# A change to a kernel

A Trainium2 kernel in Tile. Each change is traced through the code before it is run; then its result is given, and at the end why.

## The inputs

From the reference program:

~~~python
kernel_name = 'mk_adaln_d1_jaxref_r8_e7a46e'
~~~

The reference program's inputs, by name, type and shape:

~~~text
L0_attn_x: float32 [4, 512, 256]
L0_attn_wq: float32 [2048, 256]
L0_attn_wk: float32 [2048, 256]
L0_attn_wv: float32 [2048, 256]
L0_attn_wo: float32 [256, 2048]
L0_attn_q_norm_w: float32 [128]
L0_attn_k_norm_w: float32 [128]
L0_attn_rope_cos: float32 [256, 64]
L0_attn_rope_sin: float32 [256, 64]
L0_ffn_gate_weight: float32 [64, 256]
L0_ffn_Wg: float32 [64, 176, 256]
L0_ffn_Wu: float32 [64, 176, 256]
L0_ffn_Wd: float32 [64, 256, 176]
L0_ffn_Sg: float32 [352, 256]
L0_ffn_Su: float32 [352, 256]
L0_ffn_Sd: float32 [256, 352]
L0_c: float32 [4, 256]
L0_wmod: float32 [256, 1536]
~~~

## The kernel

This version passes the check below.

~~~python
from contextlib import ExitStack
import concourse.bass as bass
import concourse.tile as tile
from concourse import mybir
from concourse._compat import with_exitstack
from concourse.masks import make_identity, make_upper_triangular
F32 = mybir.dt.float32
I32 = mybir.dt.int32
U32 = mybir.dt.uint32
AF = mybir.ActivationFunctionType
ALU = mybir.AluOpType
AX = mybir.AxisListType
PSUM = bass.MemoryType.PSUM
DRAM = bass.MemoryType.DRAM
P = 128
B, T, D = 4, 512, 256
NT = B * T
KC = D // P
NI = T // P
H, HD = 16, 128
HG = 4
NG = H // HG
SOFTCAP = 50.0
EPS_RMS = 1e-6
EPS_LN = 1e-5
E, M, CAP, TOPK = 64, 176, 96, 6
EG, TOPG = 8, 3
EPG = E // EG
MC, MP = 2, 88
MS = 352
MS_CHUNKS = [(0, 128), (128, 128), (256, 96)]
GA, SB, CB, GB = 0, 1, 2, 3
@with_exitstack
def adaln_attention_moe(ctx: ExitStack, tc: tile.TileContext, x, wq, wk, wv, wo, qkw, rope,
                        gate, wgu, wd, sgu, sd, c, wmod, out):
    nc = tc.nc
    const = ctx.enter_context(tc.tile_pool(name="const", bufs=1))
    psum = ctx.enter_context(tc.tile_pool(name="psum", bufs=2, space=PSUM))
    dram = ctx.enter_context(tc.tile_pool(name="dram", bufs=1, space=DRAM))
    def bank(tag):
        return psum.tile([P, 512], F32, tag=tag, name=f"ps_{tag}")
    h2_d = dram.tile([NT, D], F32, name="h2_d")
    y_d = dram.tile([E * CAP, D], F32, name="y_d")
    ident = const.tile([P, P], F32, name="ident")
    make_identity(nc, ident)
    ones = const.tile([P, P], F32, name="ones")
    nc.gpsimd.memset(ones, 1.0)
    tri = const.tile([P, P], F32, name="tri")
    make_upper_triangular(nc, tri, val=1.0, diag=False)
    mhalf = const.tile([P, 2 * HG], F32, name="mhalf")
    nc.gpsimd.memset(mhalf, -0.5)
    before = const.tile([P, EG, EG], F32, name="before")
    nc.gpsimd.memset(before, 1.0)
    nc.gpsimd.affine_select(out=before, in_=before, pattern=[[1, EG], [-1, EG]], compare_op=ALU.is_gt,
                            fill=0.0, base=0, channel_multiplier=0)
    def iota(shape, start, step, name):
        t = const.tile(shape, F32, name=name)
        nc.gpsimd.iota(t, pattern=[[step, shape[1]]], base=start, channel_multiplier=0,
                       allow_small_or_imprecise_dtypes=True)
        return t
    expert_id = iota([P, E], 0, 1, "expert_id")
    expert_base = iota([P, E], 0, CAP, "expert_base")
    from_end = iota([E, T], NT, -1, "from_end")
    from_start = iota([E, T], 1, 1, "from_start")
    x_sb = const.tile([P, B * NI, D], F32, name="x_sb")
    hT = const.tile([P, KC, NT], F32, name="hT")
    mods = const.tile([P, B, 4, D], F32, name="mods")
    saT = const.tile([P, KC, B], F32, name="saT")
    caT = const.tile([P, KC, B], F32, name="caT")
    g_qk = const.tile([P, H], F32, name="g_qk")
    gate_sb = const.tile([P, KC, E], F32, name="gate_sb")
    cum = const.tile([P, B * NI + 1, E], F32, name="cum")
    key = const.tile([E, NT], F32, name="key")
    lasts = const.tile([E, B], F32, name="lasts")
    w_tok = const.tile([P, B * NI, 8], F32, name="w_tok")
    slot_tok = const.tile([P, B * NI, TOPK], I32, name="slot_tok")
    def load_x(b):
        nc.sync.dma_start(out=x_sb[:, b * NI:(b + 1) * NI, :], in_=x[b].rearrange("(i p) d -> p i d", p=P))
    load_x(0)
    nc.gpsimd.memset(cum[:, 0, :], 0.0)
    def modulation():
        with tc.tile_pool(name="mod", bufs=1) as mp:
            c_sb = mp.tile([P, KC, B], F32, name="c_sb")
            nc.scalar.dma_start(out=c_sb, in_=c)
            wm = mp.tile([P, KC, 6 * D], F32, name="wm")
            nc.scalar.dma_start(out=wm, in_=wmod)
            qkw_sb = mp.tile([P, 2], F32, name="qkw_sb")
            nc.scalar.dma_start(out=qkw_sb, in_=qkw)
            rope_sb = mp.tile([P, 2, H], F32, name="rope_sb")
            nc.scalar.dma_start(out=rope_sb, in_=rope)
            nc.scalar.dma_start(out=gate_sb, in_=gate)
            sil = mp.tile([P, KC, B], F32, name="sil")
            nc.scalar.activation(sil, c_sb, AF.Exp, scale=-1.0)
            nc.vector.tensor_scalar(sil, sil, 1.0, None, ALU.add)
            nc.vector.reciprocal(sil, sil)
            nc.vector.tensor_mul(sil, sil, c_sb)
            silb = mp.tile([P, KC, B, P], F32, name="silb")
            nc.vector.tensor_copy(silb, sil.unsqueeze(3).to_broadcast([P, KC, B, P]))
            ps = bank("mm")
            for j in range(4):
                for k in range(KC):
                    nc.tensor.matmul(ps[:, j * B:(j + 1) * B], wm[:, k, j * P:(j + 1) * P], sil[:, k, :],
                                     start=(k == 0), stop=(k == KC - 1))
            psv = ps[:, :4 * B].rearrange("p (j b) -> p j b", b=B)
            nc.vector.tensor_copy(saT, psv[:, 0:2, :])
            nc.vector.tensor_scalar(caT, psv[:, 2:4, :], 1.0, None, ALU.add)
            for b in range(B):
                for n in range(2):
                    ps = bank("mm")
                    for k in range(KC):
                        nc.tensor.matmul(ps, silb[:, k, b, :], wm[:, k, (1 + n) * 512:(2 + n) * 512],
                                         start=(k == 0), stop=(k == KC - 1))
                    nc.scalar.copy(mods[:, b, 2 * n:2 * n + 2, :], ps.rearrange("p (j d) -> p j d", d=D))
            nc.vector.tensor_scalar(mods[:, :, CB, :], mods[:, :, CB, :], 1.0, None, ALU.add)
            for j in (GA, GB):
                g = mods[:, :, j, :]
                a = mp.tile([P, B, D], F32, tag="gabs", name="gabs")
                s = mp.tile([P, B, D], F32, tag="gsign", name="gsign")
                nc.vector.scalar_tensor_tensor(a, g, -1.0, g, ALU.mult, ALU.max)
                nc.vector.tensor_scalar(a, a, 0.25, None, ALU.max)
                nc.vector.tensor_scalar(s, g, 0.0, 2.0, ALU.is_ge, ALU.mult)
                nc.vector.scalar_tensor_tensor(g, s, -1.0, a, ALU.add, ALU.mult)
            sq = mp.tile([P, 2, H], F32, name="rope_sq")
            nc.vector.tensor_mul(sq, rope_sb, rope_sb)
            nc.vector.tensor_add(g_qk, sq[:, 0, :], sq[:, 1, :])
            nc.vector.tensor_scalar(g_qk, g_qk, qkw_sb[:, 0:1], qkw_sb[:, 1:2], ALU.mult, ALU.mult)
    def rsqrt(pool, src, scale, eps, n, name):
        v = pool.tile([P, n], F32, tag=f"{name}v", name=f"{name}v")
        r = pool.tile([P, n], F32, tag=f"{name}r", name=f"{name}r")
        nc.gpsimd.tensor_scalar(v, src, scale, eps, ALU.mult, ALU.add)
        nc.gpsimd.tensor_tensor(r, v, mhalf[:, :n], ALU.pow)
        return r
    def layernorm(pool, b):
        st = pool.tile([P, NI, 6], F32, tag="st", name="st")
        mv = pool.tile([P, NI, 2], F32, tag="mv", name="mv")
        for i in range(NI):
            nc.vector.bn_stats(st[:, i, :], x_sb[:, b * NI + i, :])
            nc.vector.bn_aggr(mv[:, i, :], st[:, i, :])
        r = rsqrt(pool, mv[:, :, 1], 1.0, EPS_LN, NI, "ln")
        xn = pool.tile([P, NI, D], F32, tag="xn", name="xn")
        for i in range(NI):
            nc.vector.tensor_scalar(xn[:, i, :], x_sb[:, b * NI + i, :], mv[:, i, 0:1], r[:, i:i + 1],
                                    ALU.subtract, ALU.mult)
        return xn
    def transposed(src, k):
        ps = bank("tr")
        for i in range(NI):
            nc.tensor.transpose(ps[:, i * P:(i + 1) * P], src[:, i, k * P:(k + 1) * P], ident)
        return ps
    with ExitStack() as att:
        wp = att.enter_context(tc.tile_pool(name="w_att", bufs=2))
        ln = att.enter_context(tc.tile_pool(name="ln", bufs=1))
        tokp = att.enter_context(tc.tile_pool(name="tok", bufs=2))
        qkp = att.enter_context(tc.tile_pool(name="qk", bufs=2))
        vp = att.enter_context(tc.tile_pool(name="v", bufs=1))
        esp = att.enter_context(tc.tile_pool(name="es", bufs=2))
        smp = att.enter_context(tc.tile_pool(name="small", bufs=4))
        def load_group(g):
            w = {}
            for name, src in (("q", wq), ("k", wk), ("v", wv), ("o", wo)):
                w[name] = wp.tile(list(src.shape[1:]), F32, tag=f"w{name}", name=f"w{name}")
                nc.sync.dma_start(out=w[name], in_=src[g])
            return w
        weights = {0: load_group(0)}
        for b in range(1, B):
            load_x(b)
        modulation()
        rt = att.enter_context(tc.tile_pool(name="route", bufs=1))
        avp = att.enter_context(tc.tile_pool(name="av", bufs=2))
        v_tiles = []
        for n in range(2):
            t = vp.tile([P, NI, HG, HD + 1], F32, name=f"v_{n}")
            nc.gpsimd.memset(t[:, :, :, HD:HD + 1], 1.0)
            v_tiles.append(t)
        steps = [(g, b) for g in range(NG) for b in range(B)]
        qkT = {}
        def project(n, i):
            g, b = steps[n]
            if i == 0:
                qkT[n] = [qkp.tile([P, HG, T], F32, tag=f"{name}T", name=f"{name}T") for name in "qk"]
                if b == 0 and g + 1 < NG:
                    weights[g + 1] = load_group(g + 1)
                if g == 0:
                    xn = layernorm(ln, b)
                    for k in range(KC):
                        nc.vector.tensor_scalar(hT[:, k, b * T:(b + 1) * T], transposed(xn, k),
                                                caT[:, k, b:b + 1], saT[:, k, b:b + 1], ALU.mult, ALU.add)
            w = weights[g]
            lo = b * T + i * P
            ss = smp.tile([P, 2 * HG], F32, tag="ss", name="ss")
            both = []
            for j, name in enumerate("qkv"):
                ps = bank("mm")
                for k in range(KC):
                    nc.tensor.matmul(ps, hT[:, k, lo:lo + P], w[name][:, k, :], start=(k == 0), stop=(k == KC - 1))
                if name == "v":
                    nc.vector.tensor_copy(v_tiles[n % 2][:, i, :, 0:HD], ps.rearrange("p (h d) -> p h d", d=HD))
                    continue
                t = tokp.tile([P, HG * HD], F32, tag=f"tok{name}", name=f"tok{name}")
                sq = smp.tile([P, HG * HD], F32, tag="sq", name="sq", bufs=2)
                nc.scalar.copy(t, ps)
                nc.scalar.activation(sq, t, AF.Square)
                nc.vector.tensor_reduce(ss[:, j * HG:(j + 1) * HG], sq.rearrange("p (h d) -> p h d", d=HD), AX.X, ALU.add)
                both.append(t)
            r = rsqrt(smp, ss, 1.0 / HD, EPS_RMS, 2 * HG, "rms")
            for j, t in enumerate(both):
                tv = t.rearrange("p (h d) -> p h d", d=HD)
                nc.vector.tensor_mul(tv, tv, r[:, j * HG:(j + 1) * HG].unsqueeze(2).to_broadcast([P, HG, HD]))
                ps = bank("tr")
                for h in range(HG):
                    nc.tensor.transpose(ps[:, h * P:(h + 1) * P], tv[:, h, :], ident)
                pv = ps.rearrange("p (h t) -> p h t", t=P)
                dst = qkT[n][j][:, :, i * P:(i + 1) * P]
                if j == 0:
                    nc.scalar.copy(dst, pv)
                else:
                    gb = g_qk[:, g * HG:(g + 1) * HG].unsqueeze(2).to_broadcast([P, HG, P])
                    nc.vector.tensor_mul(dst, pv, gb)
        base = {0: 0, 1: 512, 3: 896, 2: 1024}
        def scores(n, h):
            qT, kT = (t[:, h, :] for t in qkT[n])
            es = esp.tile([P, 3 * 512], F32, tag="es", name="es")
            for js in ((0,), (1, 3), (2,)):
                ps = bank("sc")
                at = 0
                for j in js:
                    nc.tensor.matmul(ps[:, at:at + T - j * P], kT[:, j * P:(j + 1) * P], qT[:, j * P:],
                                     start=True, stop=True)
                    at += T - j * P
                nc.scalar.activation(es[:, base[js[0]]:base[js[0]] + at], ps[:, :at], AF.Tanh,
                                     scale=HD ** -0.5 / SOFTCAP)
            nc.scalar.activation(es[:, :1280], es[:, :1280], AF.Exp, scale=SOFTCAP)
            dg = es.rearrange("p (a q) -> p a q", q=512)[:, :, 0:P]
            nc.gpsimd.affine_select(out=dg, in_=dg, pattern=[[0, 3], [1, P]], compare_op=ALU.is_ge, fill=0.0,
                                    base=0, channel_multiplier=-1)
            d3 = es[:, base[3]:base[3] + P]
            nc.gpsimd.affine_select(out=d3, in_=d3, pattern=[[1, P]], compare_op=ALU.is_ge, fill=0.0,
                                    base=0, channel_multiplier=-1)
            return es
        attnT = {}
        def attend(n, h, es):
            if h == 0:
                attnT[n] = avp.tile([P, HG, T], F32, tag="attnT", name="attnT", bufs=1)
            at = avp.tile([P, NI, HD], F32, tag="attn", name="attn")
            for half in range(2):
                ps = bank("av")
                pv = ps[:, :2 * (HD + 1)].rearrange("p (i d) -> p i d", d=HD + 1)
                for i2 in range(2):
                    i = 2 * half + i2
                    for j in range(i + 1):
                        lo = base[j] + (i - j) * P
                        nc.tensor.matmul(pv[:, i2, :], es[:, lo:lo + P], v_tiles[n % 2][:, j, h, :],
                                         start=(j == 0), stop=(j == i))
                rd = smp.tile([P, 2, 1], F32, tag="rd", name="rd")
                nc.vector.reciprocal(rd, pv[:, :, HD:HD + 1])
                nc.vector.tensor_mul(at[:, 2 * half:2 * half + 2, :], pv[:, :, 0:HD], rd.to_broadcast([P, 2, HD]))
            ps = bank("tr")
            for i in range(NI):
                nc.tensor.transpose(ps[:, i * P:(i + 1) * P], at[:, i, :], ident)
            nc.vector.tensor_copy(attnT[n][:, h, :], ps)
        def project_out(n):
            g, b = steps[n]
            for i in range(NI):
                ps = bank("mm")
                for h in range(HG):
                    nc.tensor.matmul(ps[:, :D], attnT[n][:, h, i * P:(i + 1) * P], weights[g]["o"][:, h, :],
                                     start=(h == 0), stop=(h == HG - 1))
                t = smp.tile([P, D], F32, tag="yo", name="yo", bufs=2)
                nc.vector.tensor_mul(t, ps[:, :D], mods[:, b, GA, :])
                nc.vector.tensor_add(x_sb[:, b * NI + i, :], x_sb[:, b * NI + i, :], t)
        def route(b):
            xn = layernorm(ln, b)
            nc.vector.tensor_mul(xn, xn, mods[:, b, CB:CB + 1, :].to_broadcast([P, NI, D]))
            nc.vector.tensor_add(xn, xn, mods[:, b, SB:SB + 1, :].to_broadcast([P, NI, D]))
            nc.sync.dma_start(out=h2_d[b * T:(b + 1) * T, :].rearrange("(i p) d -> p i d", p=P), in_=xn)
            for k in range(KC):
                nc.scalar.copy(hT[:, k, b * T:(b + 1) * T], transposed(xn, k))
            ps = bank("mm")
            lg = ps[:, :NI * E].rearrange("p (i e) -> p i e", e=E)
            for i in range(NI):
                for k in range(KC):
                    nc.tensor.matmul(lg[:, i, :], hT[:, k, b * T + i * P:b * T + (i + 1) * P], gate_sb[:, k, :],
                                     start=(k == 0), stop=(k == KC - 1))
            s = rt.tile([P, NI, E], F32, name="s")
            t1 = rt.tile([P, NI], F32, name="t1")
            nc.vector.tensor_reduce(t1, lg, AX.X, ALU.max)
            nc.vector.tensor_sub(s, lg, t1.unsqueeze(2).to_broadcast([P, NI, E]))
            nc.scalar.activation(s, s, AF.Exp)
            nc.vector.tensor_reduce(t1, s, AX.X, ALU.add)
            nc.vector.reciprocal(t1, t1)
            nc.vector.tensor_mul(s, s, t1.unsqueeze(2).to_broadcast([P, NI, E]))
            gs = rt.tile([P, NI, EG], F32, name="gs")
            nc.vector.tensor_reduce(gs, s.rearrange("p i (g e) -> p i g e", e=EPG), AX.X, ALU.max)
            gt = rt.tile([P, NI, EG, EG], F32, name="gt")
            eq = rt.tile([P, NI, EG, EG], F32, name="eq")
            other = gs.unsqueeze(2).to_broadcast([P, NI, EG, EG])
            own = gs.unsqueeze(3).to_broadcast([P, NI, EG, EG])
            nc.vector.tensor_tensor(gt, other, own, ALU.is_gt)
            nc.vector.tensor_tensor(eq, other, own, ALU.is_equal)
            nc.vector.tensor_mul(eq, eq, before.unsqueeze(1).to_broadcast([P, NI, EG, EG]))
            nc.vector.tensor_add(gt, gt, eq)
            gm = rt.tile([P, NI * EG], F32, name="gm")
            nc.vector.tensor_reduce(gm, gt.rearrange("p i g k -> p (i g) k"), AX.X, ALU.add)
            nc.vector.tensor_scalar(gm, gm, TOPG - 0.5, None, ALU.is_lt)
            sg = s.rearrange("p i (g e) -> p (i g) e", e=EPG)
            nc.vector.tensor_mul(sg, sg, gm.unsqueeze(2).to_broadcast([P, NI * EG, EPG]))
            ix = rt.tile([P, NI, 8], U32, name="ix")
            for i in range(NI):
                nc.vector.max(w_tok[:, b * NI + i, :], s[:, i, :])
                nc.vector.max_index(ix[:, i, :], w_tok[:, b * NI + i, :], s[:, i, :])
            ixf = rt.tile([P, NI, 8], F32, name="ixf")
            nc.vector.tensor_copy(ixf, ix)
            one_hot = rt.tile([P, NI, TOPK, E], F32, name="one_hot")
            for i in range(NI):
                nc.vector.tensor_tensor(one_hot[:, i], expert_id.unsqueeze(1).to_broadcast([P, TOPK, E]),
                                        ixf[:, i, 0:TOPK].unsqueeze(2).to_broadcast([P, TOPK, E]), ALU.is_equal)
            mask = rt.tile([P, NI, E], F32, name="mask")
            nc.vector.tensor_reduce(mask, one_hot.rearrange("p i k e -> p i e k"), AX.X, ALU.add)
            for i in range(NI):
                nc.vector.tensor_add(cum[:, b * NI + i + 1, :], cum[:, b * NI + i, :], mask[:, i, :])
            pp = bank("mm")
            nc.tensor.matmul(pp[:, :NI * E], tri, mask.rearrange("p i e -> p (i e)"), start=True, stop=False)
            nc.tensor.matmul(pp[:, :NI * E], ones, cum[:, b * NI:(b + 1) * NI, :].rearrange("p i e -> p (i e)"),
                             start=False, stop=True)
            slot = rt.tile([P, NI, E], F32, name="slot")
            nc.vector.tensor_scalar(slot.rearrange("p i e -> p (i e)"), pp[:, :NI * E], float(CAP - 1), None, ALU.min)
            nc.vector.tensor_add(slot, slot, expert_base.unsqueeze(1).to_broadcast([P, NI, E]))
            nc.vector.tensor_mul(one_hot, one_hot, slot.unsqueeze(2).to_broadcast([P, NI, TOPK, E]))
            sf = rt.tile([P, NI, TOPK], F32, name="sf")
            nc.vector.tensor_reduce(sf, one_hot, AX.X, ALU.add)
            nc.vector.tensor_copy(slot_tok[:, b * NI:(b + 1) * NI, :], sf)
            mt = bank("tr")
            for i in range(NI):
                nc.tensor.transpose(mt[:E, i * P:(i + 1) * P], mask[:, i, :], ident)
            nc.vector.scalar_tensor_tensor(key[:, b * T:(b + 1) * T], from_end, float(-b * T), mt[:E, :],
                                           ALU.add, ALU.mult)
            tl = rt.tile([E, T], F32, name="tl")
            nc.vector.scalar_tensor_tensor(tl, from_start, float(b * T), mt[:E, :], ALU.add, ALU.mult)
            nc.vector.tensor_reduce(lasts[:, b:b + 1], tl, AX.X, ALU.max)
        for i in range(NI):
            project(0, i)
        pending = None
        def finish(n, h, es):
            attend(n, h, es)
            if h == HG - 1:
                project_out(n)
                if steps[n][0] == NG - 1:
                    route(steps[n][1])
        for n in range(len(steps)):
            for h in range(HG):
                es = scores(n, h)
                if pending is not None:
                    finish(*pending)
                if n + 1 < len(steps):
                    project(n + 1, h)
                pending = (n, h, es)
        finish(*pending)
    wexp = ctx.enter_context(tc.tile_pool(name="w_exp", bufs=5))
    ffn = ctx.enter_context(tc.tile_pool(name="ffn", bufs=1))
    work = ctx.enter_context(tc.tile_pool(name="work", bufs=3))
    sgu_sb = ffn.tile([P, KC, 2, MS], F32, name="sgu_sb")
    nc.sync.dma_start(out=sgu_sb, in_=sgu)
    sd_sb = ffn.tile([P, len(MS_CHUNKS), D], F32, name="sd_sb")
    for ci, (lo, m) in enumerate(MS_CHUNKS):
        nc.sync.dma_start(out=sd_sb[:m, ci, :], in_=sd[lo:lo + m, :])
    def load_experts(e2):
        a = wexp.tile([P, 2, KC, 2, M], F32, tag="wgu", name="wgu")
        nc.sync.dma_start(out=a, in_=wgu[2 * e2:2 * e2 + 2].rearrange("e p k g m -> p e k g m"))
        d = wexp.tile([MP, 2, MC, D], F32, tag="wd", name="wd")
        nc.sync.dma_start(out=d, in_=wd[2 * e2:2 * e2 + 2].rearrange("e p c d -> p e c d"))
        return a, d
    ysh = ffn.tile([P, B * NI, D], F32, name="ysh")
    key2 = ffn.tile([E, NT], F32, name="key2")
    top = ffn.tile([E, CAP], F32, name="top")
    def top_round(r):
        src, dst = (key, key2) if r % 2 == 0 else (key2, key)
        nc.vector.max(top[:, 8 * r:8 * r + 8], src)
        if 8 * (r + 1) < CAP:
            nc.vector.match_replace(dst, top[:, 8 * r:8 * r + 8], src, 0.0)
    def shared(b):
        hs = work.tile([P, len(MS_CHUNKS), T], F32, tag="hs", name="hs", bufs=2)
        for ci, (lo, m) in enumerate(MS_CHUNKS):
            pg, pu = bank("mm"), bank("sc")
            for gi, ps in enumerate((pg, pu)):
                for k in range(KC):
                    nc.tensor.matmul(ps[:m, :], sgu_sb[:, k, gi, lo:lo + m], hT[:, k, b * T:(b + 1) * T],
                                     start=(k == 0), stop=(k == KC - 1))
            sg = work.tile([P, T], F32, tag="sg", name="sg")
            nc.scalar.activation(sg[:m, :], pg[:m, :], AF.Silu)
            nc.vector.tensor_mul(hs[:m, ci, :], sg[:m, :], pu[:m, :])
        for i in range(NI):
            ps = bank("av")
            for ci, (lo, m) in enumerate(MS_CHUNKS):
                nc.tensor.matmul(ps[:, :D], hs[:m, ci, i * P:(i + 1) * P], sd_sb[:m, ci, :],
                                 start=(ci == 0), stop=(ci == len(MS_CHUNKS) - 1))
            nc.scalar.copy(ysh[:, b * NI + i, :], ps[:, :D])
    for r in range(CAP // 8):
        top_round(r)
        if r % 3 == 1:
            shared(r // 3)
    tab = ffn.tile([E, CAP], F32, name="tab")
    last = ffn.tile([E, 1], F32, name="last")
    nc.vector.tensor_scalar(tab, top, -1.0, float(NT), ALU.mult, ALU.add)
    nc.vector.tensor_scalar(tab, tab, float(NT - 1), None, ALU.min)
    nc.vector.tensor_reduce(last, lasts, AX.X, ALU.max)
    nc.vector.tensor_scalar(tab[:, CAP - 1:CAP], last, -1.0, 0.0, ALU.add, ALU.max)
    ps = bank("tr")
    nc.tensor.transpose(ps[:CAP, :E], tab, ident[:E, :E])
    tab_i = ffn.tile([CAP, E], I32, name="tab_i")
    nc.vector.tensor_copy(tab_i, ps[:CAP, :E])
    for e in range(E):
        if e % 2 == 0:
            a, d = load_experts(e // 2)
        xe = work.tile([CAP, D], F32, tag="xe", name="xe", bufs=6)
        nc.gpsimd.indirect_dma_start(out=xe, out_offset=None, in_=h2_d,
                                     in_offset=bass.IndirectOffsetOnAxis(ap=tab_i[:, e:e + 1], axis=0))
        ps = bank("tr")
        for k in range(KC):
            nc.tensor.transpose(ps[:, k * CAP:(k + 1) * CAP], xe[:, k * P:(k + 1) * P], ident[:CAP, :CAP])
        xT = work.tile([P, KC, CAP], F32, tag="xT", name="xT")
        nc.vector.tensor_copy(xT.rearrange("p k c -> p (k c)"), ps[:, :KC * CAP])
        gu = bank("mm")
        guv = gu[:MP, :2 * MC * CAP].rearrange("p (g m c) -> p g m c", g=2, m=MC)
        for gi in range(2):
            for m in range(MC):
                for k in range(KC):
                    nc.tensor.matmul(guv[:, gi, m, :], a[:, e % 2, k, gi, m * MP:(m + 1) * MP], xT[:, k, :],
                                     start=(k == 0), stop=(k == KC - 1))
        act = work.tile([MP, MC, CAP], F32, tag="act", name="act")
        nc.scalar.activation(act, guv[:, 0], AF.Silu)
        nc.vector.tensor_mul(act, act, guv[:, 1])
        po = bank("av")
        for m in range(MC):
            nc.tensor.matmul(po[:CAP, :D], act[:, m, :], d[:, e % 2, m, :], start=(m == 0), stop=(m == MC - 1))
        oe = work.tile([CAP, D], F32, tag="oe", name="oe")
        nc.scalar.copy(oe, po[:CAP, :D])
        nc.scalar.dma_start(out=y_d[e * CAP:(e + 1) * CAP, :], in_=oe)
    for t in range(B * NI):
        for k in range(TOPK):
            gk = work.tile([P, D], F32, tag="gk", name="gk", bufs=8)
            nc.gpsimd.indirect_dma_start(out=gk, out_offset=None, in_=y_d,
                                         in_offset=bass.IndirectOffsetOnAxis(ap=slot_tok[:, t, k:k + 1], axis=0))
            nc.vector.scalar_tensor_tensor(ysh[:, t, :], gk, w_tok[:, t, k:k + 1], ysh[:, t, :], ALU.mult, ALU.add)
        o = work.tile([P, D], F32, tag="o", name="o")
        nc.vector.tensor_mul(o, ysh[:, t, :], mods[:, t // NI, GB, :])
        nc.vector.tensor_add(o, o, x_sb[:, t, :])
        b, i = divmod(t, NI)
        nc.sync.dma_start(out=out[b, i * P:(i + 1) * P, :], in_=o)
def kernel(L0_attn_x, L0_attn_wq, L0_attn_wk, L0_attn_wv, L0_attn_wo, L0_attn_q_norm_w, L0_attn_k_norm_w,
           L0_attn_rope_cos, L0_attn_rope_sin, L0_ffn_gate_weight, L0_ffn_Wg, L0_ffn_Wu, L0_ffn_Wd, L0_ffn_Sg,
           L0_ffn_Su, L0_ffn_Sd, L0_c, L0_wmod):
    import numpy as np
    import concourse.bacc as bacc
    from concourse.bass_utils import run_bass_kernel_spmd
    def features_first(a):
        a = np.asarray(a)
        return a.reshape(a.shape[0], KC, P).transpose(2, 1, 0)
    def by_group(w):
        return np.asarray(w).reshape(NG, HG * HD, KC, P).transpose(0, 3, 2, 1)
    def for_pairs(table):
        return np.repeat(np.asarray(table)[:H], 2, axis=1).T
    Wg, Wu, Wd = (np.asarray(a) for a in (L0_ffn_Wg, L0_ffn_Wu, L0_ffn_Wd))
    wmod = np.asarray(L0_wmod)
    ins = {
        "x": np.asarray(L0_attn_x),
        "wq": by_group(L0_attn_wq),
        "wk": by_group(L0_attn_wk),
        "wv": by_group(L0_attn_wv),
        "wo": np.asarray(L0_attn_wo).reshape(D, NG, HG, HD).transpose(1, 3, 2, 0),
        "qkw": np.stack([np.asarray(L0_attn_q_norm_w), np.asarray(L0_attn_k_norm_w)], axis=1),
        "rope": np.stack([for_pairs(L0_attn_rope_cos), for_pairs(L0_attn_rope_sin)], axis=1),
        "gate": features_first(L0_ffn_gate_weight),
        "wgu": np.stack([Wg, Wu], axis=1).reshape(E, 2, M, KC, P).transpose(0, 4, 3, 1, 2),
        "wd": Wd.reshape(E, D, MC, MP).transpose(0, 3, 2, 1),
        "sgu": np.stack([features_first(L0_ffn_Sg), features_first(L0_ffn_Su)], axis=2),
        "sd": np.asarray(L0_ffn_Sd).T,
        "c": features_first(L0_c),
        "wmod": wmod.reshape(KC, P, 6 * D).transpose(1, 0, 2),
    }
    nc = bacc.Bacc("TRN2", target_bir_lowering=False, num_devices=1)
    arrays, args = {}, []
    for name, a in ins.items():
        a = np.ascontiguousarray(a)
        arrays[f"in_{name}"] = a
        args.append(nc.dram_tensor(f"in_{name}", a.shape, mybir.dt.from_np(a.dtype), kind="ExternalInput").ap())
    args.append(nc.dram_tensor("out_0", (B, T, D), F32, kind="ExternalOutput").ap())
    with tile.TileContext(nc) as tc:
        adaln_attention_moe(tc, *args)
    r = run_bass_kernel_spmd(nc, [arrays], core_ids=[0])
    return r.results[0]["out_0"]
~~~

## The check

Each version is built for the chip and then run in the instruction-level simulator with its race detector on. The run must end, and the outputs must be finite and agree with the reference within bounds. A version can fail by a data race, a semaphore race, a deadlock, NaN or inf, wrong values, a read of memory that it has not written, or a refusal by the build. The simulator fills memory that was never written with NaN and refuses most reads of bytes that still belong to an earlier tile. Tile gives a tile its slot at its first write; tiles of one tag take their slots in the order in which the code first writes them, while other ready work may be reordered; a deadlock over slots is found when the kernel is built.

## Change 1, to the kernel above

~~~diff
--- before.py
+++ after.py
@@ -30,6 +30,7 @@
 MS = 352
 MS_CHUNKS = [(0, 128), (128, 128), (256, 96)]
 GA, SB, CB, GB = 0, 1, 2, 3
+MANUAL = {mybir.EngineType.PE, mybir.EngineType.Activation, mybir.EngineType.DVE, mybir.EngineType.Pool}
 @with_exitstack
 def adaln_attention_moe(ctx: ExitStack, tc: tile.TileContext, x, wq, wk, wv, wo, qkw, rope,
                         gate, wgu, wd, sgu, sd, c, wmod, out):
@@ -41,6 +42,7 @@
         return psum.tile([P, 512], F32, tag=tag, name=f"ps_{tag}")
     h2_d = dram.tile([NT, D], F32, name="h2_d")
     y_d = dram.tile([E * CAP, D], F32, name="y_d")
+    mod_d = dram.tile([1, B * 4 * D], F32, name="mod_d")
     ident = const.tile([P, P], F32, name="ident")
     make_identity(nc, ident)
     ones = const.tile([P, P], F32, name="ones")
@@ -74,69 +76,24 @@
     lasts = const.tile([E, B], F32, name="lasts")
     w_tok = const.tile([P, B * NI, 8], F32, name="w_tok")
     slot_tok = const.tile([P, B * NI, TOPK], I32, name="slot_tok")
-    def load_x(b):
-        nc.sync.dma_start(out=x_sb[:, b * NI:(b + 1) * NI, :], in_=x[b].rearrange("(i p) d -> p i d", p=P))
+    def load_x(b, eng=nc.sync):
+        eng.dma_start(out=x_sb[:, b * NI:(b + 1) * NI, :], in_=x[b].rearrange("(i p) d -> p i d", p=P))
     load_x(0)
     nc.gpsimd.memset(cum[:, 0, :], 0.0)
-    def modulation():
-        with tc.tile_pool(name="mod", bufs=1) as mp:
-            c_sb = mp.tile([P, KC, B], F32, name="c_sb")
-            nc.scalar.dma_start(out=c_sb, in_=c)
-            wm = mp.tile([P, KC, 6 * D], F32, name="wm")
-            nc.scalar.dma_start(out=wm, in_=wmod)
-            qkw_sb = mp.tile([P, 2], F32, name="qkw_sb")
-            nc.scalar.dma_start(out=qkw_sb, in_=qkw)
-            rope_sb = mp.tile([P, 2, H], F32, name="rope_sb")
-            nc.scalar.dma_start(out=rope_sb, in_=rope)
-            nc.scalar.dma_start(out=gate_sb, in_=gate)
-            sil = mp.tile([P, KC, B], F32, name="sil")
-            nc.scalar.activation(sil, c_sb, AF.Exp, scale=-1.0)
-            nc.vector.tensor_scalar(sil, sil, 1.0, None, ALU.add)
-            nc.vector.reciprocal(sil, sil)
-            nc.vector.tensor_mul(sil, sil, c_sb)
-            silb = mp.tile([P, KC, B, P], F32, name="silb")
-            nc.vector.tensor_copy(silb, sil.unsqueeze(3).to_broadcast([P, KC, B, P]))
-            ps = bank("mm")
-            for j in range(4):
-                for k in range(KC):
-                    nc.tensor.matmul(ps[:, j * B:(j + 1) * B], wm[:, k, j * P:(j + 1) * P], sil[:, k, :],
-                                     start=(k == 0), stop=(k == KC - 1))
-            psv = ps[:, :4 * B].rearrange("p (j b) -> p j b", b=B)
-            nc.vector.tensor_copy(saT, psv[:, 0:2, :])
-            nc.vector.tensor_scalar(caT, psv[:, 2:4, :], 1.0, None, ALU.add)
-            for b in range(B):
-                for n in range(2):
-                    ps = bank("mm")
-                    for k in range(KC):
-                        nc.tensor.matmul(ps, silb[:, k, b, :], wm[:, k, (1 + n) * 512:(2 + n) * 512],
-                                         start=(k == 0), stop=(k == KC - 1))
-                    nc.scalar.copy(mods[:, b, 2 * n:2 * n + 2, :], ps.rearrange("p (j d) -> p j d", d=D))
-            nc.vector.tensor_scalar(mods[:, :, CB, :], mods[:, :, CB, :], 1.0, None, ALU.add)
-            for j in (GA, GB):
-                g = mods[:, :, j, :]
-                a = mp.tile([P, B, D], F32, tag="gabs", name="gabs")
-                s = mp.tile([P, B, D], F32, tag="gsign", name="gsign")
-                nc.vector.scalar_tensor_tensor(a, g, -1.0, g, ALU.mult, ALU.max)
-                nc.vector.tensor_scalar(a, a, 0.25, None, ALU.max)
-                nc.vector.tensor_scalar(s, g, 0.0, 2.0, ALU.is_ge, ALU.mult)
-                nc.vector.scalar_tensor_tensor(g, s, -1.0, a, ALU.add, ALU.mult)
-            sq = mp.tile([P, 2, H], F32, name="rope_sq")
-            nc.vector.tensor_mul(sq, rope_sb, rope_sb)
-            nc.vector.tensor_add(g_qk, sq[:, 0, :], sq[:, 1, :])
-            nc.vector.tensor_scalar(g_qk, g_qk, qkw_sb[:, 0:1], qkw_sb[:, 1:2], ALU.mult, ALU.mult)
     def rsqrt(pool, src, scale, eps, n, name):
         v = pool.tile([P, n], F32, tag=f"{name}v", name=f"{name}v")
         r = pool.tile([P, n], F32, tag=f"{name}r", name=f"{name}r")
         nc.gpsimd.tensor_scalar(v, src, scale, eps, ALU.mult, ALU.add)
         nc.gpsimd.tensor_tensor(r, v, mhalf[:, :n], ALU.pow)
         return r
-    def layernorm(pool, b):
+    def statistics(pool, b):
         st = pool.tile([P, NI, 6], F32, tag="st", name="st")
         mv = pool.tile([P, NI, 2], F32, tag="mv", name="mv")
         for i in range(NI):
             nc.vector.bn_stats(st[:, i, :], x_sb[:, b * NI + i, :])
             nc.vector.bn_aggr(mv[:, i, :], st[:, i, :])
-        r = rsqrt(pool, mv[:, :, 1], 1.0, EPS_LN, NI, "ln")
+        return mv, rsqrt(pool, mv[:, :, 1], 1.0, EPS_LN, NI, "ln")
+    def normalized(pool, b, mv, r):
         xn = pool.tile([P, NI, D], F32, tag="xn", name="xn")
         for i in range(NI):
             nc.vector.tensor_scalar(xn[:, i, :], x_sb[:, b * NI + i, :], mv[:, i, 0:1], r[:, i:i + 1],
@@ -148,6 +105,7 @@
             nc.tensor.transpose(ps[:, i * P:(i + 1) * P], src[:, i, k * P:(k + 1) * P], ident)
         return ps
     with ExitStack() as att:
+        att.enter_context(tc.manual_schedule(engines=MANUAL))
         wp = att.enter_context(tc.tile_pool(name="w_att", bufs=2))
         ln = att.enter_context(tc.tile_pool(name="ln", bufs=1))
         tokp = att.enter_context(tc.tile_pool(name="tok", bufs=2))
@@ -155,60 +113,67 @@
         vp = att.enter_context(tc.tile_pool(name="v", bufs=1))
         esp = att.enter_context(tc.tile_pool(name="es", bufs=2))
         smp = att.enter_context(tc.tile_pool(name="small", bufs=4))
-        def load_group(g):
-            w = {}
-            for name, src in (("q", wq), ("k", wk), ("v", wv), ("o", wo)):
-                w[name] = wp.tile(list(src.shape[1:]), F32, tag=f"w{name}", name=f"w{name}")
-                nc.sync.dma_start(out=w[name], in_=src[g])
-            return w
-        weights = {0: load_group(0)}
-        for b in range(1, B):
-            load_x(b)
-        modulation()
-        rt = att.enter_context(tc.tile_pool(name="route", bufs=1))
-        avp = att.enter_context(tc.tile_pool(name="av", bufs=2))
+        steps = [(b, g) for b in range(B) for g in range(NG)]
+        NS = len(steps)
+        NU = NS * HG
+        weights = {}
+        def load_weights(n, names):
+            for name in names:
+                src = {"q": wq, "k": wk, "v": wv, "o": wo}[name]
+                t = wp.tile(list(src.shape[1:]), F32, tag=f"w{name}", name=f"w{name}")
+                nc.sync.dma_start(out=t, in_=src[steps[n][1]])
+                weights[n, name] = t
         v_tiles = []
         for n in range(2):
             t = vp.tile([P, NI, HG, HD + 1], F32, name=f"v_{n}")
             nc.gpsimd.memset(t[:, :, :, HD:HD + 1], 1.0)
             v_tiles.append(t)
-        steps = [(g, b) for g in range(NG) for b in range(B)]
+        def attention_input(b):
+            xn = normalized(ln, b, *statistics(ln, b))
+            yield
+            for k in range(KC):
+                nc.vector.tensor_scalar(hT[:, k, b * T:(b + 1) * T], transposed(xn, k),
+                                        caT[:, k, b:b + 1], saT[:, k, b:b + 1], ALU.mult, ALU.add)
+            yield
         qkT = {}
-        def project(n, i):
-            g, b = steps[n]
-            if i == 0:
-                qkT[n] = [qkp.tile([P, HG, T], F32, tag=f"{name}T", name=f"{name}T") for name in "qk"]
-                if b == 0 and g + 1 < NG:
-                    weights[g + 1] = load_group(g + 1)
-                if g == 0:
-                    xn = layernorm(ln, b)
-                    for k in range(KC):
-                        nc.vector.tensor_scalar(hT[:, k, b * T:(b + 1) * T], transposed(xn, k),
-                                                caT[:, k, b:b + 1], saT[:, k, b:b + 1], ALU.mult, ALU.add)
-            w = weights[g]
-            lo = b * T + i * P
+        held = {}
+        def product(u, name):
+            n, i = divmod(u, HG)
+            lo = steps[n][0] * T + i * P
+            ps = bank("mm")
+            for k in range(KC):
+                nc.tensor.matmul(ps, hT[:, k, lo:lo + P], weights[n, name][:, k, :], start=(k == 0), stop=(k == KC - 1))
+            return ps
+        def project_qk(u):
             ss = smp.tile([P, 2 * HG], F32, tag="ss", name="ss")
             both = []
-            for j, name in enumerate("qkv"):
-                ps = bank("mm")
-                for k in range(KC):
-                    nc.tensor.matmul(ps, hT[:, k, lo:lo + P], w[name][:, k, :], start=(k == 0), stop=(k == KC - 1))
-                if name == "v":
-                    nc.vector.tensor_copy(v_tiles[n % 2][:, i, :, 0:HD], ps.rearrange("p (h d) -> p h d", d=HD))
-                    continue
+            for j, name in enumerate("qk"):
+                ps = product(u, name)
                 t = tokp.tile([P, HG * HD], F32, tag=f"tok{name}", name=f"tok{name}")
                 sq = smp.tile([P, HG * HD], F32, tag="sq", name="sq", bufs=2)
                 nc.scalar.copy(t, ps)
                 nc.scalar.activation(sq, t, AF.Square)
                 nc.vector.tensor_reduce(ss[:, j * HG:(j + 1) * HG], sq.rearrange("p (h d) -> p h d", d=HD), AX.X, ALU.add)
                 both.append(t)
-            r = rsqrt(smp, ss, 1.0 / HD, EPS_RMS, 2 * HG, "rms")
+            held[u] = both, rsqrt(smp, ss, 1.0 / HD, EPS_RMS, 2 * HG, "rms")
+        def scale_qk(u):
+            both, r = held[u]
             for j, t in enumerate(both):
                 tv = t.rearrange("p (h d) -> p h d", d=HD)
                 nc.vector.tensor_mul(tv, tv, r[:, j * HG:(j + 1) * HG].unsqueeze(2).to_broadcast([P, HG, HD]))
+        def project_v(u):
+            n, i = divmod(u, HG)
+            nc.vector.tensor_copy(v_tiles[n % 2][:, i, :, 0:HD], product(u, "v").rearrange("p (h d) -> p h d", d=HD))
+        def transpose_qk(u):
+            n, i = divmod(u, HG)
+            g = steps[n][1]
+            if i == 0:
+                qkT[n] = [qkp.tile([P, HG, T], F32, tag=f"{name}T", name=f"{name}T") for name in "qk"]
+            both, _ = held.pop(u)
+            for j, t in enumerate(both):
                 ps = bank("tr")
                 for h in range(HG):
-                    nc.tensor.transpose(ps[:, h * P:(h + 1) * P], tv[:, h, :], ident)
+                    nc.tensor.transpose(ps[:, h * P:(h + 1) * P], t[:, h * HD:(h + 1) * HD], ident)
                 pv = ps.rearrange("p (h t) -> p h t", t=P)
                 dst = qkT[n][j][:, :, i * P:(i + 1) * P]
                 if j == 0:
@@ -217,9 +182,11 @@
                     gb = g_qk[:, g * HG:(g + 1) * HG].unsqueeze(2).to_broadcast([P, HG, P])
                     nc.vector.tensor_mul(dst, pv, gb)
         base = {0: 0, 1: 512, 3: 896, 2: 1024}
-        def scores(n, h):
+        es_of, at_of, attnT = {}, {}, {}
+        def scores(u):
+            n, h = divmod(u, HG)
             qT, kT = (t[:, h, :] for t in qkT[n])
-            es = esp.tile([P, 3 * 512], F32, tag="es", name="es")
+            es = es_of[u] = esp.tile([P, 3 * 512], F32, tag="es", name="es")
             for js in ((0,), (1, 3), (2,)):
                 ps = bank("sc")
                 at = 0
@@ -236,12 +203,10 @@
             d3 = es[:, base[3]:base[3] + P]
             nc.gpsimd.affine_select(out=d3, in_=d3, pattern=[[1, P]], compare_op=ALU.is_ge, fill=0.0,
                                     base=0, channel_multiplier=-1)
-            return es
-        attnT = {}
-        def attend(n, h, es):
-            if h == 0:
-                attnT[n] = avp.tile([P, HG, T], F32, tag="attnT", name="attnT", bufs=1)
-            at = avp.tile([P, NI, HD], F32, tag="attn", name="attn")
+        def attend(u):
+            n, h = divmod(u, HG)
+            es = es_of.pop(u)
+            at = at_of[u] = avp.tile([P, NI, HD], F32, tag="attn", name="attn")
             for half in range(2):
                 ps = bank("av")
                 pv = ps[:, :2 * (HD + 1)].rearrange("p (i d) -> p i d", d=HD + 1)
@@ -254,27 +219,37 @@
                 rd = smp.tile([P, 2, 1], F32, tag="rd", name="rd")
                 nc.vector.reciprocal(rd, pv[:, :, HD:HD + 1])
                 nc.vector.tensor_mul(at[:, 2 * half:2 * half + 2, :], pv[:, :, 0:HD], rd.to_broadcast([P, 2, HD]))
+        def transpose_attn(u):
+            n, h = divmod(u, HG)
+            if h == 0:
+                attnT[n] = avp.tile([P, HG, T], F32, tag="attnT", name="attnT", bufs=1)
+            at = at_of.pop(u)
             ps = bank("tr")
             for i in range(NI):
                 nc.tensor.transpose(ps[:, i * P:(i + 1) * P], at[:, i, :], ident)
             nc.vector.tensor_copy(attnT[n][:, h, :], ps)
         def project_out(n):
-            g, b = steps[n]
+            b = steps[n][0]
             for i in range(NI):
                 ps = bank("mm")
                 for h in range(HG):
-                    nc.tensor.matmul(ps[:, :D], attnT[n][:, h, i * P:(i + 1) * P], weights[g]["o"][:, h, :],
+                    nc.tensor.matmul(ps[:, :D], attnT[n][:, h, i * P:(i + 1) * P], weights[n, "o"][:, h, :],
                                      start=(h == 0), stop=(h == HG - 1))
                 t = smp.tile([P, D], F32, tag="yo", name="yo", bufs=2)
                 nc.vector.tensor_mul(t, ps[:, :D], mods[:, b, GA, :])
                 nc.vector.tensor_add(x_sb[:, b * NI + i, :], x_sb[:, b * NI + i, :], t)
         def route(b):
-            xn = layernorm(ln, b)
+            mv, r = statistics(ln, b)
+            yield
+            xn = normalized(ln, b, mv, r)
+            yield
             nc.vector.tensor_mul(xn, xn, mods[:, b, CB:CB + 1, :].to_broadcast([P, NI, D]))
             nc.vector.tensor_add(xn, xn, mods[:, b, SB:SB + 1, :].to_broadcast([P, NI, D]))
             nc.sync.dma_start(out=h2_d[b * T:(b + 1) * T, :].rearrange("(i p) d -> p i d", p=P), in_=xn)
+            yield
             for k in range(KC):
                 nc.scalar.copy(hT[:, k, b * T:(b + 1) * T], transposed(xn, k))
+            yield
             ps = bank("mm")
             lg = ps[:, :NI * E].rearrange("p (i e) -> p i e", e=E)
             for i in range(NI):
@@ -286,11 +261,13 @@
             nc.vector.tensor_reduce(t1, lg, AX.X, ALU.max)
             nc.vector.tensor_sub(s, lg, t1.unsqueeze(2).to_broadcast([P, NI, E]))
             nc.scalar.activation(s, s, AF.Exp)
+            yield
             nc.vector.tensor_reduce(t1, s, AX.X, ALU.add)
             nc.vector.reciprocal(t1, t1)
             nc.vector.tensor_mul(s, s, t1.unsqueeze(2).to_broadcast([P, NI, E]))
             gs = rt.tile([P, NI, EG], F32, name="gs")
             nc.vector.tensor_reduce(gs, s.rearrange("p i (g e) -> p i g e", e=EPG), AX.X, ALU.max)
+            yield
             gt = rt.tile([P, NI, EG, EG], F32, name="gt")
             eq = rt.tile([P, NI, EG, EG], F32, name="eq")
             other = gs.unsqueeze(2).to_broadcast([P, NI, EG, EG])
@@ -304,20 +281,25 @@
             nc.vector.tensor_scalar(gm, gm, TOPG - 0.5, None, ALU.is_lt)
             sg = s.rearrange("p i (g e) -> p (i g) e", e=EPG)
             nc.vector.tensor_mul(sg, sg, gm.unsqueeze(2).to_broadcast([P, NI * EG, EPG]))
+            yield
             ix = rt.tile([P, NI, 8], U32, name="ix")
             for i in range(NI):
                 nc.vector.max(w_tok[:, b * NI + i, :], s[:, i, :])
                 nc.vector.max_index(ix[:, i, :], w_tok[:, b * NI + i, :], s[:, i, :])
             ixf = rt.tile([P, NI, 8], F32, name="ixf")
             nc.vector.tensor_copy(ixf, ix)
+            yield
             one_hot = rt.tile([P, NI, TOPK, E], F32, name="one_hot")
             for i in range(NI):
                 nc.vector.tensor_tensor(one_hot[:, i], expert_id.unsqueeze(1).to_broadcast([P, TOPK, E]),
                                         ixf[:, i, 0:TOPK].unsqueeze(2).to_broadcast([P, TOPK, E]), ALU.is_equal)
+            yield
             mask = rt.tile([P, NI, E], F32, name="mask")
             nc.vector.tensor_reduce(mask, one_hot.rearrange("p i k e -> p i e k"), AX.X, ALU.add)
+            yield
             for i in range(NI):
                 nc.vector.tensor_add(cum[:, b * NI + i + 1, :], cum[:, b * NI + i, :], mask[:, i, :])
+            yield
             pp = bank("mm")
             nc.tensor.matmul(pp[:, :NI * E], tri, mask.rearrange("p i e -> p (i e)"), start=True, stop=False)
             nc.tensor.matmul(pp[:, :NI * E], ones, cum[:, b * NI:(b + 1) * NI, :].rearrange("p i e -> p (i e)"),
@@ -325,10 +307,12 @@
             slot = rt.tile([P, NI, E], F32, name="slot")
             nc.vector.tensor_scalar(slot.rearrange("p i e -> p (i e)"), pp[:, :NI * E], float(CAP - 1), None, ALU.min)
             nc.vector.tensor_add(slot, slot, expert_base.unsqueeze(1).to_broadcast([P, NI, E]))
+            yield
             nc.vector.tensor_mul(one_hot, one_hot, slot.unsqueeze(2).to_broadcast([P, NI, TOPK, E]))
             sf = rt.tile([P, NI, TOPK], F32, name="sf")
             nc.vector.tensor_reduce(sf, one_hot, AX.X, ALU.add)
             nc.vector.tensor_copy(slot_tok[:, b * NI:(b + 1) * NI, :], sf)
+            yield
             mt = bank("tr")
             for i in range(NI):
                 nc.tensor.transpose(mt[:E, i * P:(i + 1) * P], mask[:, i, :], ident)
@@ -337,24 +321,109 @@
             tl = rt.tile([E, T], F32, name="tl")
             nc.vector.scalar_tensor_tensor(tl, from_start, float(b * T), mt[:E, :], ALU.add, ALU.mult)
             nc.vector.tensor_reduce(lasts[:, b:b + 1], tl, AX.X, ALU.max)
-        for i in range(NI):
-            project(0, i)
-        pending = None
-        def finish(n, h, es):
-            attend(n, h, es)
-            if h == HG - 1:
-                project_out(n)
-                if steps[n][0] == NG - 1:
-                    route(steps[n][1])
-        for n in range(len(steps)):
-            for h in range(HG):
-                es = scores(n, h)
-                if pending is not None:
-                    finish(*pending)
-                if n + 1 < len(steps):
-                    project(n + 1, h)
-                pending = (n, h, es)
-        finish(*pending)
+            yield
+        queue = []
+        def pieces(u):
+            b, at = divmod(u - NG * HG - 1, NG * HG)
+            if at == 0 and 0 <= b < B - 1:
+                queue.append(route(b))
+            b, at = divmod(u + 12, NG * HG)
+            if at == 0 and 0 < b < B:
+                queue.insert(0, attention_input(b))
+            while queue and next(queue[0], queue) is queue:
+                queue.pop(0)
+        mod = ExitStack()
+        mp = mod.enter_context(tc.tile_pool(name="mod", bufs=1))
+        c_sb = mp.tile([P, KC, B], F32, name="c_sb")
+        nc.scalar.dma_start(out=c_sb, in_=c)
+        wm = mp.tile([P, KC, 6 * D], F32, name="wm")
+        nc.scalar.dma_start(out=wm[:, :, :2 * D], in_=wmod[:, :, :2 * D])
+        load_weights(0, "qkvo")
+        load_weights(1, "o")
+        qkw_sb = mp.tile([P, 2], F32, name="qkw_sb")
+        nc.scalar.dma_start(out=qkw_sb, in_=qkw)
+        rope_sb = mp.tile([P, 2, H], F32, name="rope_sb")
+        nc.scalar.dma_start(out=rope_sb, in_=rope)
+        nc.scalar.dma_start(out=wm[:, :, 2 * D:], in_=wmod[:, :, 2 * D:])
+        nc.scalar.dma_start(out=gate_sb, in_=gate)
+        for b in range(1, B):
+            load_x(b, nc.scalar)
+        sil = mp.tile([P, KC, B], F32, name="sil")
+        nc.scalar.activation(sil, c_sb, AF.Exp, scale=-1.0)
+        nc.vector.tensor_scalar(sil, sil, 1.0, None, ALU.add)
+        nc.vector.reciprocal(sil, sil)
+        nc.vector.tensor_mul(sil, sil, c_sb)
+        first = attention_input(0)
+        next(first)
+        ps = bank("mm")
+        for j in range(4):
+            for k in range(KC):
+                nc.tensor.matmul(ps[:, j * B:(j + 1) * B], wm[:, k, j * P:(j + 1) * P], sil[:, k, :],
+                                 start=(k == 0), stop=(k == KC - 1))
+        psv = ps[:, :4 * B].rearrange("p (j b) -> p j b", b=B)
+        nc.vector.tensor_copy(saT, psv[:, 0:2, :])
+        nc.vector.tensor_scalar(caT, psv[:, 2:4, :], 1.0, None, ALU.add)
+        next(first)
+        rsq = mp.tile([P, 2, H], F32, name="rope_sq")
+        nc.vector.tensor_mul(rsq, rope_sb, rope_sb)
+        nc.vector.tensor_add(g_qk, rsq[:, 0, :], rsq[:, 1, :])
+        nc.vector.tensor_scalar(g_qk, g_qk, qkw_sb[:, 0:1], qkw_sb[:, 1:2], ALU.mult, ALU.mult)
+        def modulation():
+            rows = mp.tile([B, 4, D], F32, name="rows")
+            for n in range(2):
+                ps = bank("av")
+                for k in range(KC):
+                    nc.tensor.matmul(ps[:B, :], sil[:, k, :], wm[:, k, (1 + n) * 512:(2 + n) * 512],
+                                     start=(k == 0), stop=(k == KC - 1))
+                nc.vector.tensor_copy(rows[:, 2 * n:2 * n + 2, :], ps[:B, :].rearrange("p (j d) -> p j d", d=D))
+            nc.vector.tensor_scalar(rows[:, CB, :], rows[:, CB, :], 1.0, None, ALU.add)
+            a = mp.tile([B, D], F32, name="gabs")
+            s = mp.tile([B, D], F32, name="gsign")
+            for j in (GA, GB):
+                g = rows[:, j, :]
+                nc.vector.scalar_tensor_tensor(a, g, -1.0, g, ALU.mult, ALU.max)
+                nc.vector.tensor_scalar(a, a, 0.25, None, ALU.max)
+                nc.vector.tensor_scalar(s, g, 0.0, 2.0, ALU.is_ge, ALU.mult)
+                nc.vector.scalar_tensor_tensor(g, s, -1.0, a, ALU.add, ALU.mult)
+            nc.scalar.dma_start(out=mod_d.rearrange("a (b n) -> (a b) n", b=B), in_=rows.rearrange("b j d -> b (j d)"))
+            nc.scalar.dma_start(out=mods.rearrange("p b j d -> p (b j d)"), in_=mod_d.to_broadcast([P, B * 4 * D]))
+        modulation()
+        mod.close()
+        rt = att.enter_context(tc.tile_pool(name="route", bufs=1))
+        avp = att.enter_context(tc.tile_pool(name="av", bufs=2))
+        for u in range(-HG, NU + 2):
+            p, s, a, t = u + HG, u, u - 1, u - 2
+            if 0 <= p < NU:
+                n, i = divmod(p, HG)
+                if i == 0 and n + 1 < NS:
+                    load_weights(n + 1, "qkv")
+                project_qk(p)
+                if u < 0:
+                    project_v(p)
+            if 0 <= t < NU:
+                transpose_attn(t)
+            if -HG < u <= 0:
+                scale_qk(p - 1)
+                transpose_qk(p - 1)
+            if 0 <= s < NU:
+                scores(s)
+            if u >= 0 and p < NU:
+                scale_qk(p)
+            if 0 <= a < NU:
+                attend(a)
+            if u >= 0 and p < NU:
+                project_v(p)
+            if t >= 0 and t % HG == HG - 1:
+                project_out(t // HG)
+                if t // HG + 2 < NS:
+                    load_weights(t // HG + 2, "o")
+            if u >= 0 and p < NU:
+                transpose_qk(p)
+            pieces(u)
+        while queue:
+            pieces(NU + 2)
+        for _ in route(B - 1):
+            pass
     wexp = ctx.enter_context(tc.tile_pool(name="w_exp", bufs=5))
     ffn = ctx.enter_context(tc.tile_pool(name="ffn", bufs=1))
     work = ctx.enter_context(tc.tile_pool(name="work", bufs=3))
~~~

### Trace

1. The diff, hunk by hunk.
   - `MANUAL` lists PE, Activation, DVE and Pool. `mod_d` is a DRAM row of B*4*D = 4096 floats.
   - `load_x` takes an engine. The old `modulation` is removed.
   - `layernorm` splits into `statistics` (tags st, mv, lnv, lnr) and `normalized` (tag xn), all in pool `ln`.
   - `tc.manual_schedule(engines=MANUAL)` covers the attention block.
   - `steps` becomes batch-major. `load_weights` uses tags wq, wk, wv, wo. `attention_input` is a generator writing `hT`.
   - Projection splits into `project_qk`, `scale_qk`, `project_v` and `transpose_qk`.
   - `scores`, `attend`, `transpose_attn` are indexed by unit u. `route` becomes a generator with yields.
   - `pieces`, a `queue`, a new modulation through `mod_d`, and a loop over u from -4 to 65 replace the old driver.

2. What the manual schedule implies. The four compute engines follow the written order, as the name and the carefully staggered loop state. A slot wait on one of them therefore holds everything written after it on that engine. Each rotating tag must have its previous holder's last reader written earlier than the new first write, or at least be reachable without passing the blocked instruction.

3. Weights. `wp` has bufs=2. At u=-4, p=0, qkv of step 1 are loaded beside step 0. At u=0, p=4, step 2 takes step 0's slots; step 0's last reader, `project_v(3)`, was at u=-1. At u=56, p=60, step 15 is current and `n + 1 < NS` stops the load. For "o", steps 0 and 1 load up front, and step t//4+2 loads just after `project_out(t//4)`. The slot is free each time.

4. tok tiles, bufs=2. At u=-3, `project_qk(1)` precedes `transpose_qk(0)`, so two are live. At u=-2, `project_qk(2)` takes unit 0's slot, already read at u=-3. At u=0, `project_qk(4)` takes unit 2's slot, transposed at u=-1; units 3 and 4 are then transposed in that trip. Later trips keep one live. Closed.

5. qT, kT and v. Does step 2 overwrite step 0 too early? At u=4, p=8: `attend(3)` reads `v_tiles[0]`, and only afterwards `project_v(8)` writes `v_tiles[0]`. `transpose_qk(8)` takes the qT/kT slots of step 0, last read by `scores(3)` at u=3. `transpose_qk(3)` at u=0 comes before `scores(0)`. Ordered.

6. es, attn, attnT. At u, `scores(u)` and es of u-1 are live: two slots; es of u-2 was read by `attend` at u-1. `transpose_attn(u-2)` precedes `attend(u-1)`, which suits bufs=2 for attn. attnT has bufs=1: step 1 starts at t=4, u=6, and `project_out(0)` ran at u=5. All free.

7. Modulation. `rows` is [4, 4, 256], written by DVE copies of `ps[:B, :]`, which has all four rows. `mod_d` is written, then read by broadcast; the dependency is on one tracked DRAM tile, and both transfers need the completion wait that Tile inserts, since the Trainium skill page "DMA: Bandwidth & Descriptors" says two DMAs through one engine are not ordered. Column order b, j, d agrees on both sides. `mods` is first read by `project_out(0)` at u=5. No fault here.

8. PSUM stays at four tags of two banks, and each new use (`bank("av")` for `rows`, `bank("mm")` in `product`) is evacuated by the lines that follow. Space: the mod pool loses `silb` and the wide gabs/gsign tiles, so it shrinks.

9. `pieces`, the batch starts. `attention_input(b)` is inserted when u+12 = 16b: u = 4, 20, 36. `route(b)` is appended when u-17 = 16b: u = 17, 33, 49. `next(queue[0], queue)` runs one segment of the head per trip; an exhausted head is popped and the next entry then runs. At u=4 the queue is empty, so batch 1 runs at u=4 and u=5, well before p=16 at u=12. Batch 0's `x_sb` is final at u=17, since t=15 gives `project_out(3)` before `pieces(17)`.

10. Does `attention_input` interrupt a `route` that still holds an `ln` tile? Segments of `route(0)`: u=17 `statistics`; u=18 `normalized`, which writes xn; u=19 the two DVE ops on xn and the h2 DMA. The fourth segment, `nc.scalar.copy(hT[...], transposed(xn, k))`, still reads xn. At u=20, `queue.insert(0, attention_input(2))` puts the other generator in front, and its first segment is `normalized(ln, b, *statistics(ln, b))`.

11. The slot. Pool `ln` is `bufs=1` and `xn` is allocated with tag "xn" and no bufs override. Batch 2's xn first write, on DVE at u=20, needs the only slot. That slot is released after every accessor of `route(0)`'s xn, including the eight PE transposes of its fourth segment. st, mv, lnv and lnr are not held: their last readers ran by u=18.

12. Can those transposes go first? At u=21 the head is still `attention_input(2)`, which writes `transposed(xn, k)` of the new tile on PE. At u=22 it is exhausted and popped, and only then does `route(0)`'s fourth segment emit its transposes. In PE order the new transposes stand before the old ones, and they need the new xn from DVE. DVE waits for the slot, the slot for the old transposes, and those for the new transposes ahead of them on PE. Even without those, the u=21 work on PE, such as `transpose_qk(25)`, needs `scale_qk(25)`, a DVE op behind the blocked write. The cycle closes.

13. The same recurs at u=36, with `route(1)` started at u=33. The final `route(3)` runs alone after the queue is drained, so it is clean.

14. Forecast. The other rotations hold by explicit ordering. The xn slot is requested while its holder has readers written later on an in-order engine, on every schedule. Slots are given during the build, so the build should find this deadlock before any value is computed.

Verdict before the run: it deadlocks (chance of passing: 4 in 100).

### Result

The version deadlocked.

~~~text
DeadlockException: Deadlock detected!
Tile wo_2368 (needed by I-2369, InstDMACopy from kernel.py::124) is waiting for a slot of tag 'wo' (without tag= or offset=, a tile's tag is its name) of pool 'w_att' (bufs=2); all of that tag's slots are held by wo_1617, wo_1972.
Tile wq_2577 (needed by I-2578, InstDMACopy from kernel.py::124) is waiting for a slot of tag 'wq' (without tag= or offset=, a tile's tag is its name) of pool 'w_att' (bufs=2); all of that tag's slots are held by wq_1788, wq_2165.
Tile wk_2579 (needed by I-2580, InstDMACopy from kernel.py::124) is waiting for a slot of tag 'wk' (without tag= or offset=, a tile's tag is its name) of pool 'w_att' (bufs=2); all of that tag's slots are held by wk_1790, wk_2167.
Tile wv_2581 (needed by I-2582, InstDMACopy from kernel.py::124) is waiting for a slot of tag 'wv' (without tag= or offset=, a tile's tag is its name) of pool 'w_att' (bufs=2); all of that tag's slots are held by wv_1792, wv_2169.
Tile xn_2265 (needed by I-2266, InstTensorScalarPtr from kernel.py::99) is waiting for a slot of tag 'xn' (without tag= or offset=, a tile's tag is its name) of pool 'ln' (bufs=1); all of that tag's slots are held by xn_2079.
If the tiles on a line above must be live at the same time, raise bufs= for their tag or give some of them another tag.
  line 556, in kernel: with tile.TileContext(nc) as tc:
~~~

## Trying a fix

Steps 10 to 12 already found this fault. In the message, `xn_2265`, needed by I-2266, is the `xn` requested by `attention_input(2)` at u=20, and `xn_2079` is the tile that `route(0)` still has to transpose. The waiting `wo`, `wq`, `wk` and `wv` loads follow from it. Here the insertion is to come after the fourth segment.

~~~diff
--- before.py
+++ after.py
@@ -328,5 +328,5 @@
             if at == 0 and 0 <= b < B - 1:
                 queue.append(route(b))
-            b, at = divmod(u + 12, NG * HG)
+            b, at = divmod(u + 11, NG * HG)
             if at == 0 and 0 < b < B:
                 queue.insert(0, attention_input(b))
~~~

The insertions move to u = 5, 21 and 37. `route(0)` and `route(1)` then emit their last `xn` transposes at u=20 and u=36, before the new write. Batch 2's `hT` is ready at u=22, ahead of p=32 at u=28. `route(0)` still ends at u=32, before `route(1)` starts. No space is added. The remaining risk is a race or build refusal that the deadlock hid, since nothing after scheduling has run. Chance of passing: 85 in 100.

The patched version passed the check.

The pass confirms that moving the insertions one trip later removes the deadlock; the patched version was not run on a chip. The patch cures the fault for the check. It gives up one trip of lead: batch 2's `hT` is written at u=22 instead of u=21, still ahead of u=28. A second slot for `xn` is no mend as the space stands: it needs 4,096 more bytes a partition, and the attention block's pools leave less than that of about 208 KiB.

## Why change 1 failed

The rule comes from the code and the message: under `manual_schedule`, a slot's last reader must not stand, by engine order or by data, behind the write that waits for it. The kernel before the change also had one `xn` slot, but `route` was a single call there, so no other `layernorm` was written between its `xn` and its transposes.

On a chip. The build stops while the instructions are being ordered, so no program exists and nothing reaches a chip.

The trace in hindsight. The forecast before the run was right. Steps 9 to 12 decided it, and they hold: the insertion at u=20, the single `xn` slot, and the eight transposes (KC 2 times NI 4) deferred to u=22.

Step 2 rested on a guess, "as the name", that `manual_schedule` keeps the written order; the code of that call is not printed, and the deadlock supports it. Step 3's "The slot is free each time" holds for the written order; the weight lines in the message likely follow from the `xn` block. Step 13's recurrence at u=36 was not seen on its own, as the build stopped with the first block; the patched version moves that insertion to u=37 as well.

To carry over. When straight-line code becomes generators interleaved by a queue under a manual schedule, list for each tag the place of a tile's last read and the place of the first write that takes over its slot (with `bufs=1`, that of the next tile), including trips where another generator is inserted at the head. The read must not stand, by engine order or by data, behind that write.
